# A change to a kernel

A Trainium2 kernel in raw Bass for eight cores. Each change is traced through the code before it is run; then its result is given, and at the end why.

## The inputs

From the reference program:

~~~python
kernel_name = 'mk_seq_postln_d1_jaxref_1024_abcb57'
def setup_inputs(seed: int = 0):
    np.random.seed(seed)
    _w = jnp.asarray
    def _L0_attn_setup():
        import jax, jax.numpy as jnp
        import numpy as np
        NUM_HEADS = 16
        HIDDEN = 1024
        ATTN_DIM = 64
        HEAD_OUT = 64
        OUT_DIM = 1024
        BATCH, SEQ = (2, 2048)
        def _split_heads(y, h):
            b, s, _ = y.shape
            return y.reshape(b, s, h, -1).transpose(0, 2, 1, 3)
        key = jax.random.key(seed)
        ks = jax.random.split(key, 9)
        s_in = 1.0 / np.sqrt(HIDDEN)
        s_o = 1.0 / np.sqrt(NUM_HEADS * HEAD_OUT)
        return {'x': jax.random.normal(ks[0], (BATCH, SEQ, HIDDEN), dtype=jnp.float32), 'Wq': jax.random.uniform(ks[1], (HIDDEN, NUM_HEADS * ATTN_DIM), jnp.float32, -s_in, s_in), 'bq': jax.random.uniform(ks[2], (NUM_HEADS * ATTN_DIM,), jnp.float32, -s_in, s_in), 'Wk': jax.random.uniform(ks[3], (HIDDEN, NUM_HEADS * ATTN_DIM), jnp.float32, -s_in, s_in), 'bk': jax.random.uniform(ks[4], (NUM_HEADS * ATTN_DIM,), jnp.float32, -s_in, s_in), 'Wv': jax.random.uniform(ks[5], (HIDDEN, NUM_HEADS * HEAD_OUT), jnp.float32, -s_in, s_in), 'bv': jax.random.uniform(ks[6], (HIDDEN, NUM_HEADS * HEAD_OUT)[1:], jnp.float32, -s_in, s_in), 'Wo': jax.random.uniform(ks[7], (NUM_HEADS * HEAD_OUT, OUT_DIM), jnp.float32, -s_o, s_o), 'bo': jax.random.uniform(ks[8], (OUT_DIM,), jnp.float32, -s_o, s_o)}
    _L0_attn_in = _L0_attn_setup()
    def _L0_ffn_setup():
        import jax, jax.numpy as jnp
        import numpy as np
        N_EMBD = 1024
        N_STATE = 4096
        key = jax.random.key(seed)
        k_x, k_w1, k_b1, k_w2, k_b2 = jax.random.split(key, 5)
        x = jax.random.normal(k_x, (4, 2048, N_EMBD), dtype=jnp.float32)
        w1 = jax.random.normal(k_w1, (N_EMBD, N_STATE), dtype=jnp.float32) * (1.0 / np.sqrt(N_EMBD))
        b1 = jax.random.normal(k_b1, (N_STATE,), dtype=jnp.float32) * 0.02
        w2 = jax.random.normal(k_w2, (N_STATE, N_EMBD), dtype=jnp.float32) * (1.0 / np.sqrt(N_STATE))
        b2 = jax.random.normal(k_b2, (N_EMBD,), dtype=jnp.float32) * 0.02
        return {'x': x, 'w1': w1, 'b1': b1, 'w2': w2, 'b2': b2}
    _L0_ffn_in = _L0_ffn_setup()
    _d = {
        "L0_attn_x": _L0_attn_in["x"],
        "L0_attn_Wq": _L0_attn_in["Wq"],
        "L0_attn_bq": _L0_attn_in["bq"],
        "L0_attn_Wk": _L0_attn_in["Wk"],
        "L0_attn_bk": _L0_attn_in["bk"],
        "L0_attn_Wv": _L0_attn_in["Wv"],
        "L0_attn_bv": _L0_attn_in["bv"],
        "L0_attn_Wo": _L0_attn_in["Wo"],
        "L0_attn_bo": _L0_attn_in["bo"],
        "L0_ffn_w1": _L0_ffn_in["w1"],
        "L0_ffn_b1": _L0_ffn_in["b1"],
        "L0_ffn_w2": _L0_ffn_in["w2"],
        "L0_ffn_b2": _L0_ffn_in["b2"],
    }
    _x0 = _d["L0_attn_x"]
    _d["L0_attn_x"] = jax.random.normal(jax.random.fold_in(jax.random.key(seed), 1), (8, 4096, 1024), dtype=_x0.dtype)
    del _x0
    return _d
~~~

## The kernel

This version passes the check below. Parts that the changes do not touch are left out, as marked.

~~~python
import numpy as np
from contextlib import ExitStack
import concourse.bass as bass
import concourse.mybir as mybir
from concourse.bass_utils import run_bass_kernel_spmd
F32 = mybir.dt.float32
BF16 = mybir.dt.bfloat16
AF = mybir.ActivationFunctionType
ALU = mybir.AluOpType
AXX = mybir.AxisListType.X
S = 4096
E = 1024
NP = 8
NQ = 8
NHC = 32
NDS = 16
ND = NQ * NP * NDS
NES = 8
NW = 10
NWB = 96
VW = 32 * 192
LAG = 4
EPS = 1e-5
SCALE = 0.125
U_D, U_T, U_F1, U_F2, U_END = 64, 128, 144, 400, 592
QUOTA = [4] * 36 + [0] + [4] * 48 + [64, 4, 4, 28] + [4] * 39
L_GELU = (85, 88)
START = 4
KG = 7 * 8
NG = 52
G_D, G_T, G_F1, G_F2 = 8, 10, 14, 46
CUM = [sum(QUOTA[:i + 1]) for i in range(len(QUOTA))]
ROWS = {"lo": slice(0, 64), "hi": slice(64, 128), "all": slice(0, 128)}
def due(u):
    return next((i for i, c in enumerate(CUM) if c >= u), len(QUOTA))
def slot(u):
    l = due(u)
    return 5 * l + 1 + min(u - 1 - (CUM[l - 1] if l else 0), 3)
def split(J):
    if J >= ND or J % NDS == 0:
        return False
    if J < 2 * KG - 2:
        return True
    if J < 128 + START:
        return False
    l = (J - START) % 128
    if J < 256 + START and U_D < CUM[l] <= U_T:
        return False
    return QUOTA[l] == 4 and not U_T < CUM[l] <= U_F1
def group(pq, gi):
    return KG + NG * pq + gi - (2 if pq or gi >= G_D else 0)
def f2_place(pq, q4):
    if q4 < 3:
        return pq, U_F2 + 64 * q4, G_F2 + 2 * q4
    if pq < NQ - 1:
        return pq + 1, U_D, G_D
    return pq, U_END, NG
def f2_group(pq, q4, ab):
    b, _, gi = f2_place(pq, q4)
    return group(b, gi + ab)
def rs_index(pq, which, tp):
    if which == 0:
        return 4 * pq + tp - (1 if pq else 0)
    return 4 * pq + 2 if tp == 0 else min(4 * pq + 5, 4 * NQ - 1)
def f2_order():
    seq = [(0, h) for h in range(LAG)]
    for h in range(LAG, NHC, 2):
        seq += [(1, h - LAG), (1, h - LAG + 1), (0, h), (0, h + 1)]
    return seq + [(1, h) for h in range(NHC - LAG, NHC)]
F2_SEQ = f2_order()
F2_ENDS = (F2_SEQ.index((0, NHC - 1)) + 1, 64)
def fill_bank(J, i):
    if J < 2 * KG - 2:
        return (J // 2 + 1) % 2
    l = (J - START) % 128
    u = CUM[l - 1] + i
    if u < U_D:
        return (u // 8) % 2
    if u < U_T:
        return F2_SEQ[u - U_D][0]
    if u < U_F2:
        return (G_F1 + (u - U_F1) // 8) % 2
    return F2_SEQ[(u - U_F2) % 64][0]
def same_bank(J0, J1):
    return bool({fill_bank(J0, 2), fill_bank(J0, 3)} & {fill_bank(J1, 0), fill_bank(J1, 1)})
CHUNKS = ([("x", 0, i) for i in range(2)] + [("q", 0, i) for i in range(4)]
          + [("v", 0, i) for i in range(4)] + [("x", st, i) for st in (1, 2, 3) for i in range(2)]
          + [("k", 0, i) for i in range(4)] + [("x", st, i) for st in (4, 5, 6, 7) for i in range(2)])
ACT_CASTS = {-1: (0, 2), 1: (4,), 3: (6,), 5: (8,), 7: (10,), 9: (12,), 11: (14,), 13: (16,),
             15: (18,), 17: (20,), 19: (22,), 21: (24,), 23: (26,)}
DVE_CASTS = {-1: (1, 3, 5, 7), 1: (9,), 4: (11,), 7: (13,), 9: (15,), 11: (17,), 13: (19,),
             15: (21,), 17: (23,), 19: (25,), 21: (27,)}
NST = 4
def build():
    nc = bass.Bass("TRN2", target_bir_lowering=False)
    def dram_in(name, shape):
        return nc.dram_tensor(name, shape, F32, kind="ExternalInput").ap()
# ... lines 98 to 106 left out
    bo_d = dram_in("bo", [1, E])
    w1_d = dram_in("w1", [NHC * 128, 1024])
    b1_d = dram_in("b1", [128, NHC])
    w2_d = dram_in("w2", [2 * 16 * 128, 1024])
    b2_d = dram_in("b2", [1, E])
    id_d = dram_in("idm", [128, 128])
    y_d = nc.dram_tensor("y", [S, E], F32, kind="ExternalOutput").ap()
    def scratch(name, shape):
        return nc.dram_tensor(name, shape, BF16, kind="Internal").ap()
    q_d = scratch("q_scr", [NQ * 128, S])
    k_d = scratch("k_scr", [NP * 128, S])
    v_d = scratch("v_scr", [NP * 128, VW])
    w1s_d = scratch("w1_scr", [NHC * 128, 1024])
    w2s_d = scratch("w2_scr", [2 * 16 * 128, 1024])
    with ExitStack() as st0:
        def SB(*a):
            return st0.enter_context(nc.sbuf_tensor(*a))
        def PS(*a):
            return st0.enter_context(nc.psum_tensor(*a))
        def sem(name):
            return st0.enter_context(nc.semaphore(name))
        ld_c, ld_id = sem("ld_c"), sem("ld_id")
        ld_st = [sem(f"ld_st{i}") for i in range(NST)]
        act_cast, dve_cast = sem("act_cast"), sem("dve_cast")
# ... lines 131 to 136 left out
        pe_q, act_q = sem("pe_q"), sem("act_q")
        pe_v, dve_v = sem("pe_v"), sem("dve_v")
        pe_kap, dve_kap = sem("pe_kap"), sem("dve_kap")
        pe_k0, dve_k0 = sem("pe_k0"), sem("dve_k0")
        ld_k = [sem("ld_k0"), sem("ld_k1")]
        ld_v = [sem("ld_v0"), sem("ld_v1")]
        ld_q = [sem(f"ld_q{i}") for i in range(NP)]
        pe_s, act_exp = sem("pe_s"), sem("act_exp")
        pe_pv, pe_o, pe_lo = sem("pe_pv"), sem("pe_o"), sem("pe_lo")
        pe_hi = sem("pe_hi")
        dve_raw, dve_dd = sem("dve_raw"), sem("dve_dd")
        dve_rc, dve_norm = sem("dve_rc"), sem("dve_norm")
        pe_fill, dve_fill = sem("pe_fill"), sem("dve_fill")
        ld_h = [sem("ld_h0"), sem("ld_h1")]
        gp_bo, gp_b2 = sem("gp_bo"), sem("gp_b2")
        dve_st, dve_agg, act_ln, act_rs = sem("dve_st"), sem("dve_agg"), sem("act_ln"), sem("act_rs")
        dve_h1b, gp_h1, dve_y = sem("dve_h1b"), sem("gp_h1"), sem("dve_y")
        ld_w = [sem(f"ld_w{i}") for i in range(NW)]
        pe_w2, act_gelu = sem("pe_w2"), sem("act_gelu")
        out_y = [sem("out_y0"), sem("out_y1")]
        eps_pp = SB("eps_pp", [128, 1], F32)
        idb = SB("idb", [128, 128], BF16)
        bq_pp = SB("bq_pp", [128, 8], F32)
        bk_pp = SB("bk_pp", [128, 8], F32)
        kap_pp = SB("kap_pp", [128, 8], F32)
        b1_pp = SB("b1_pp", [128, NHC], F32)
        xpart = SB("xpart", [128, NQ * 8], F32)
        xmean = SB("xmean", [128, 8], F32)
        xmean_b = SB("xmean_b", [128, 8], BF16)
        st_sb = SB("st_sb", [128, 8 * 12], F32)
        mv_sb = SB("mv_sb", [128, 8 * 2], F32)
        lnv_sb = SB("lnv_sb", [128, 8], F32)
        rs_sb = SB("rs_sb", [128, 8], F32)
        bo_bc = SB("bo_bc", [128, E], F32)
        b2_bc = SB("b2_bc", [128, E], F32)
        q_sb = SB("q_sb", [128, NP * 512], BF16)
        with ExitStack() as stA:
            def SBA(*a):
                return stA.enter_context(nc.sbuf_tensor(*a))
# ... lines 176 to 191 left out
        h_sb = [[SB(f"h_sb{i}_{t}", [128, E], F32) for t in range(4)] for i in range(2)]
        h1b_sb = [SB(f"h1b_sb{i}", [128, E], BF16) for i in range(2)]
        h1T_sb = SB("h1T_sb", [128, 8 * 512], BF16)
        hT_sb = SB("hT_sb", [128, NHC * 512], BF16)
        w_sb = w_lo + [SB(f"w_sb{i}", [128, 1024], BF16) for i in range(6, NW)]
        ps_s = [PS("ps_s0", [128, 1024], F32), PS("ps_s1", [128, 1024], F32)]
        ps_od = [PS("ps_od0", [128, 512], F32), PS("ps_od1", [128, 512], F32)]
        pf = [PS("pf0", [128, 512], F32), PS("pf1", [128, 512], F32)]
        qbank = [ps_s[i // 2][:, (i % 2) * 512:(i % 2 + 1) * 512] for i in range(4)]
        vbank = [ps_od[0], ps_od[1], pf[0], pf[1]]
        def block_starts(J):
            if J >= 128 + START and (J - START) % 128 == 0:
                return J // 128 - 1
            return None
        def cast_views(i):
            kind, st, n = CHUNKS[i]
            if kind == "x":
                c0 = st * 4096 + n * 2048
                return xT[:, c0:c0 + 2048], xst[i % NST][:]
            dst = {"q": wq_sb, "k": wk_sb, "v": wv_sb}[kind]
            return (bass.AP(dst, n * 256, [[8 * E, 128], [E, 8], [1, 256]]),
                    bass.AP(xst[i % NST], 0, [[2048, 128], [256, 8], [1, 256]]))
        def wait_chunk(e, kind, st, n):
            i = CHUNKS.index((kind, st, n))
            e.wait_ge((act_cast, dve_cast)[i % 2], i // 2 + 1)
# ... lines 217 to 279 left out
        def pe_part(J, part):
            if split(J):
                return part
            return "all" if part == "lo" else None
        def pe_mm(e, out, lhsT, rhs, part, start, stop):
            r = ROWS[part]
            if part == "all":
                return e.matmul(out, lhsT, rhs, start=start, stop=stop)
            return e.matmul(out, lhsT[r, :], rhs[r, :], start=start and part == "hi",
                            stop=stop and part == "lo", tile_position=(r.start, 0))
        def pe_kproj(e, J, part, i):
# ... lines 291 to 296 left out
            if cc == 0 and n >= 2 and part != "lo":
                e.wait_ge(dve_fill, n - 1)
            m = pe_mm(e, pf[n % 2][:],
                      wk_sb[:, cc * E + p * 128: cc * E + (p + 1) * 128],
                      xT[:, (st * 8 + cc) * 512:(st * 8 + cc + 1) * 512],
                      part, cc == 0, cc == 7)
            if cc == 7 and part != "hi":
                m.then_inc(pe_fill, 1)
        def pe_scores(e, g):
            pair, kc = g // 32, g % 32
            qc, p = pair // NP, pair % NP
            if kc == 0:
# ... lines 309 to 311 left out
                elif p:
                    e.wait_ge(dve_fill, 8 * p)
            for hh in range(2):
                m = e.matmul(ps_s[g % 2][:, hh * 512:(hh + 1) * 512],
# ... lines 316 to 321 left out
        def pe_values(e, j, part, i):
# ... lines 323 to 325 left out
            kc = g % 32
            if part != "hi":
                if j == ND - 1 and i == 0:
                    e.wait_ge(act_exp, 2 * ND)
# ... lines 330 to 339 left out
            else:
                m = e.matmul(ps_od[hh][:], vals, probs, start=(kc == 0 and part == "lo"),
                             stop=(kc == 31 and part == "hi"), tile_position=(r.start, 0))
            if part == "lo" and i % 2:
                m.then_inc(pe_lo, 1)
            elif part == "hi" and i == 1:
                m.then_inc(pe_hi, 1)
            elif part != "lo" and i == 3:
# ... lines 348 to 350 left out
            return m
        def pe_bank(e, n):
            e.wait_ge(dve_fill, n - 1)
        def pe_f2_waits(e, pq, q4, i):
            for ab, hc in F2_SEQ[i:i + 4]:
                n = NWB * pq + NHC + q4 * 16 + hc // 2
                if hc == 0:
                    pe_bank(e, f2_group(pq, q4, ab))
                if ab == 0 and hc % 2 == 0:
                    e.wait_ge(ld_w[n % NW], 16 * (n // NW + 1))
                if q4 == 0 and ab == 0 and hc in (0, 24):
                    e.wait_ge(act_gelu, 2 * pq + 1 + hc // 24)
        def pe_f2(e, pq, q4, which, k):
            b, u0, g0 = f2_place(pq, q4)
            tp = q4 // 2
            for i, (ab, hc) in enumerate(F2_SEQ):
                u = u0 + i + 1
                part = pe_part(128 * (b + 1) + START + due(u), which)
                while k < 5 * due(u):
                    yield
                    k += 1
                if part in ("hi", "all") and i % 4 == 0:
                    pe_f2_waits(e, pq, q4, i)
                while k < slot(u):
                    yield
                    k += 1
                if part is None:
                    continue
                n = NWB * pq + NHC + q4 * 16 + hc // 2
                t0 = hc * 512 + (2 * tp + ab) * 128
                m = pe_mm(e, pf[ab][:], hT_sb[:, t0:t0 + 128],
                          w_sb[n % NW][:, (hc % 2) * 512:(hc % 2 + 1) * 512],
                          part, hc == 0, hc == NHC - 1)
                if part != "hi":
                    if hc == NHC - 1:
                        m.then_inc(pe_fill, 1)
                    elif ab == 1 and hc % 2 == 1:
                        m.then_inc(pe_w2, 1)
            return k
        def pe_post(e, pq, which):
            k = 0
            for tt in range(4):
                for half in range(2):
                    gi = tt * 2 + half
                    for cc in range(8):
                        u = gi * 8 + cc + 1
                        part = pe_part(128 * (pq + 1) + START + due(u), which)
                        while k < 5 * due(u):
                            yield
                            k += 1
                        if part in ("hi", "all") and cc == 0:
                            pe_bank(e, group(pq, gi))
                            if gi == 0:
                                e.wait_ge(ld_wo, 16)
                                e.wait_ge(dve_norm, 2 * NP * (pq + 1))
                        while k < slot(u):
                            yield
                            k += 1
                        if part is None:
                            continue
                        m = pe_mm(e, pf[gi % 2][:],
                                  o_sb[pq % 2][:, cc * 512 + tt * 128: cc * 512 + (tt + 1) * 128],
                                  wo_sb[:, cc * E + half * 512: cc * E + (half + 1) * 512],
                                  part, cc == 0, cc == 7)
                        if part != "hi" and cc == 7:
                            m.then_inc(pe_fill, 1)
            if pq:
                k = yield from pe_f2(e, pq - 1, 3, which, k)
            for tt in range(4):
                gi = G_T + tt
                while k < slot(U_T + 4 * tt + 4):
                    yield
                    k += 1
                if which == "hi":
                    continue
                pe_bank(e, group(pq, gi))
                e.wait_ge(dve_h1b, 4 * pq + tt + 1)
                if pq == 0 and tt == 0:
                    e.wait_ge(ld_id, 16)
                tb = pf[gi % 2][:].bitcast(BF16)
                for cc in range(8):
                    m = e.transpose(tb[:, cc * 128:(cc + 1) * 128],
                                    h1b_sb[tt % 2][:, cc * 128:(cc + 1) * 128], idb[:])
                m.then_inc(pe_fill, 1)
            for hc in range(NHC):
                gi = G_F1 + hc
                n = NWB * pq + hc
                for cc in range(8):
                    u = U_F1 + hc * 8 + cc + 1
                    part = pe_part(128 * (pq + 1) + START + due(u), which)
                    while k < 5 * due(u):
                        yield
                        k += 1
                    if part in ("hi", "all") and cc == 0:
                        pe_bank(e, group(pq, gi))
                        e.wait_ge(ld_w[n % NW], 16 * (n // NW + 1))
                        if hc == 0:
                            e.wait_ge(dve_fill, group(pq, G_F1))
                    while k < slot(u):
                        yield
                        k += 1
                    if part is None:
                        continue
                    m = pe_mm(e, pf[gi % 2][:], w_sb[n % NW][:, cc * 128:(cc + 1) * 128],
                              h1T_sb[:, cc * 512:(cc + 1) * 512], part, cc == 0, cc == 7)
                    if part != "hi" and cc == 7:
                        m.then_inc(pe_fill, 1)
            for q4 in range(3):
                k = yield from pe_f2(e, pq, q4, which, k)
            if pq == NQ - 1:
                yield from pe_f2(e, pq, 3, which, k)
        def pe_program(e):
            pe_stage_a(e)
            first, second = [], []
            n = 0
            for J in range(ND + 1):
                pq = block_starts(J - 1)
                if pq is not None:
                    second.append(pe_post(e, pq, "lo"))
                for post in second:
# ... lines 471 to 474 left out
                for i in range(4):
                    if values and i % 2 == 0:
                        m = pe_values(e, J - 2, "hi", i)
                        late = i == 2 or same_bank(J - 1, J - 1)
                        m.wait_op(pe_lo, 2 * n if late else 2 * n - 1, "sem-ge")
# ... lines 480 to 483 left out
                    if values and i % 2:
                        pe_values(e, J - 2, "hi", i)
                pq = block_starts(J)
                if pq is not None:
                    first.append(pe_post(e, pq, "hi"))
                for post in first:
                    next(post, None)
# ... lines 491 to 493 left out
                for i in range(4):
# ... lines 495 to 501 left out
                    if J < 2 * KG - 2:
                        pe_kproj(e, J, "hi", i)
                    for post in first:
                        next(post, None)
# ... lines 506 to 511 left out
        def act_casts(e, n):
            for i in ACT_CASTS.get(n, ()):
                dst, src = cast_views(i)
                e.wait_ge(ld_st[i % NST], 16 * (i // NST + 1))
                e.activation(dst, src, AF.Copy).then_inc(act_cast, 1)
# ... lines 517 to 529 left out
        def act_exps(e, g):
            if g == 0:
                e.wait_ge(v_out[0], 64)
                e.wait_ge(v_out[1], 64)
            if g >= NES:
                e.wait_ge(pe_pv, (g - NES) // 2 + 1)
            e.activation(es_sb[g % NES][:], ps_s[g % 2][:], AF.Exp, scale=SCALE,
                         ).wait_op(pe_s, g + 1, "sem-ge").then_inc(act_exp, 1)
        def act_rstd(e, pq, which, tp):
            n = rs_index(pq, which, tp)
            c = which * 4 + tp * 2
            e.wait_ge(dve_agg, 2 * (n + 1))
            e.activation(lnv_sb[:, c:c + 2], bass.AP(mv_sb, 2 * c + 1, [[16, 128], [2, 2]]),
                         AF.Ln, bias=eps_pp[:, 0:1]).then_inc(act_ln, 1)
            e.wait_ge(act_ln, n + 1)
            e.activation(rs_sb[:, c:c + 2], lnv_sb[:, c:c + 2], AF.Exp,
                         scale=-0.5).then_inc(act_rs, 1)
        def act_post(e, pq):
            l = 0
            for tp in range(2):
                while l < due(32 * (tp + 1)) + 4:
                    yield
                    l += 1
                act_rstd(e, pq, 0, tp)
            if pq:
                while l < due(U_T) + 4:
                    yield
                    l += 1
                act_rstd(e, pq - 1, 1, 1)
            while l < L_GELU[0]:
                yield
                l += 1
            e.wait_ge(dve_fill, group(pq, G_F1 + 24))
            e.activation(hT_sb[:, 0:24 * 512], hT_sb[:, 0:24 * 512], AF.Gelu).then_inc(act_gelu, 1)
            while l < L_GELU[1]:
                yield
                l += 1
            e.wait_ge(dve_fill, group(pq, G_F1 + 32))
            e.activation(hT_sb[:, 24 * 512:], hT_sb[:, 24 * 512:], AF.Gelu).then_inc(act_gelu, 1)
            while l < due(U_F2 + 128) + 2:
                yield
                l += 1
            act_rstd(e, pq, 1, 0)
            if pq == NQ - 1:
                act_rstd(e, pq, 1, 1)
        def act_program(e):
            act_stage_a(e)
            posts = []
            for J in range(ND + 1):
                if J < ND:
                    act_exps(e, 2 * J)
                pq = block_starts(J - 1)
                if pq is not None:
                    posts.append(act_post(e, pq))
                for post in posts:
# ... lines 585 to 590 left out
        def dve_casts(e, n):
            for i in DVE_CASTS.get(n, ()):
                dst, src = cast_views(i)
                e.wait_ge(ld_st[i % NST], 16 * (i // NST + 1))
                e.tensor_copy(dst, src).then_inc(dve_cast, 1)
        def dve_sums(e, st):
            wait_chunk(e, "x", st, 0)
            wait_chunk(e, "x", st, 1)
            e.reduce_sum(xpart[:, st * 8:(st + 1) * 8],
                         bass.AP(xT, st * 4096, [[NQ * 4096, 128], [512, 8], [1, 512]]),
                         axis=AXX).then_inc(dve_xsum, 1)
            if st == NQ - 1:
                e.wait_ge(dve_xsum, NQ)
                e.reduce_sum(xmean[:], bass.AP(xpart, 0, [[NQ * 8, 128], [1, 8], [8, NQ]]),
                             axis=AXX).then_inc(dve_mean, 1)
                e.wait_ge(dve_mean, 1)
                e.tensor_scalar(xmean_b[:], xmean[:], 1.0 / S, None,
                                ALU.mult).then_inc(dve_mean, 1)
        def dve_stage_a(e):
            e.memset(eps_pp[:], EPS).then_inc(dve_const, 1)
            for i in range(2):
                e.memset(bass.AP(vst[i], 64, [[VW, 128], [192, 32], [1, 64]]), 1.0).then_inc(dve_const, 1)
            dve_casts(e, -1)
            e.wait_ge(ld_c, 16 * 6)
            for st in range(NQ):
                if st >= 2:
                    e.wait_ge(v_out[st % 2], 16 * (st // 2))
                for half in range(2):
                    for j in range(4):
                        n = st * 8 + half * 4 + j
                        e.wait_ge(pe_v, n + 1)
                        e.tensor_tensor(
                            bass.AP(vst[st % 2], half * 4 * 768 + j * 192,
                                    [[VW, 128], [768, 4], [128, 2], [1, 64]]),
                            bass.AP(vbank[n % 4], 0, [[512, 128], [128, 4], [64, 2], [1, 64]]),
                            bass.AP(bv_bc, half * 512, [[E, 128], [128, 4], [64, 2], [1, 64]]),
                            ALU.add).then_inc(dve_v, 1)
                        dve_casts(e, n)
# ... lines 629 to 638 left out
        def dve_kproj(e, n):
            p, st = n // 8 + 1, n % 8
            if p >= 2 and st == 0:
                e.wait_ge(k_out[p % 2], 16 * (p // 2))
            e.wait_ge(pe_fill, n + 1)
            e.tensor_scalar(k_sb[p % 2][:, st * 512:(st + 1) * 512], pf[n % 2][:],
                            bk_pp[:, p:p + 1], kap_pp[:, p:p + 1],
                            ALU.add, ALU.subtract).then_inc(dve_fill, 1)
        def dve_normalize(e, J):
            pair, dj = J // NDS - 1, J % NDS
# ... lines 649 to 666 left out
            if dj == 2:
                if qc >= 2 and p == 0:
                    e.wait_ge(pe_fill, group(qc - 2, 7) + 1)
                e.wait_ge(dve_rc, 2 * (pair + 1))
                for hh in range(2):
                    rows = slice(64 * hh, 64 * hh + 64)
                    e.tensor_tensor(o_sb[qc % 2][rows, p * 512:(p + 1) * 512], raw_sb[hh][rows, :],
                                    dd_sb[rows, :], ALU.mult).then_inc(dve_norm, 1)
        def dve_stats(e, pq, which, tt, half):
            h = h_sb[pq % 2][tt]
            c0 = (which * 4 + tt) * 12 + half * 6
            e.bn_stats(st_sb[:, c0:c0 + 6], h[:, half * 512:(half + 1) * 512]).then_inc(dve_st, 1)
        def dve_mean_var(e, pq, which, tt):
            c = which * 4 + tt
            e.bn_aggr(mv_sb[:, 2 * c:2 * c + 2], st_sb[:, c * 12:(c + 1) * 12]).then_inc(dve_agg, 1)
        def dve_apply(e, pq, which, tt):
            c = which * 4 + tt
            h = h_sb[pq % 2][tt]
            e.wait_ge(act_rs, rs_index(pq, which, tt // 2) + 1)
            if which == 0 and tt >= 2:
                e.wait_ge(pe_fill, group(pq, G_T + tt - 2) + 1)
            dst, signal = (h, dve_y) if which else (h1b_sb[tt % 2], dve_h1b)
            e.tensor_scalar(dst[:], h[:], mv_sb[:, 2 * c:2 * c + 1], rs_sb[:, c:c + 1],
                            ALU.subtract, ALU.mult).then_inc(signal, 1)
        def dve_transposed(e, pq, tt):
            gi = G_T + tt
            e.wait_ge(pe_fill, group(pq, gi) + 1)
            e.tensor_copy(bass.AP(h1T_sb, tt * 128, [[4096, 128], [512, 8], [1, 128]]),
                          pf[gi % 2][:].bitcast(BF16).rearrange("p (c t) -> p c t", c=8),
                          ).then_inc(dve_fill, 1)
        def dve_f2(e, pq, q4, nst, l):
            b, u0, g0 = f2_place(pq, q4)
            half = q4 % 2
            cols = slice(half * 512, (half + 1) * 512)
            for ab in range(2):
                tt = 2 * (q4 // 2) + ab
                h = h_sb[pq % 2][tt]
                n = group(b, g0 + ab)
                while l < due(u0 + F2_ENDS[ab]):
                    yield
                    l += 1
                e.wait_ge(pe_fill, n + 1)
                e.wait_ge(gp_b2, 4 * pq + tt + 1)
                e.tensor_tensor(h[:, cols], pf[ab][:], h[:, cols], ALU.add).then_inc(dve_fill, 1)
                e.wait_ge(dve_fill, n + 1)
                dve_stats(e, pq, 1, tt, half)
                nst += 1
                if half:
                    e.wait_ge(dve_st, nst)
                    dve_mean_var(e, pq, 1, tt)
            return nst, l
        def dve_post(e, pq):
            h = h_sb[pq % 2]
            l = 0
            nst = 16 * pq - (2 if pq else 0)
            for tt in range(4):
                for half in range(2):
                    gi = 2 * tt + half
                    n = group(pq, gi)
                    cols = slice(half * 512, (half + 1) * 512)
                    while l < due(8 * gi + 8):
                        yield
                        l += 1
                    e.wait_ge(pe_fill, n + 1)
                    e.wait_ge(gp_bo, 4 * pq + tt + 1)
                    e.tensor_tensor(h[tt][:, cols], pf[gi % 2][:], h[tt][:, cols],
                                    ALU.add).then_inc(dve_fill, 1)
                    e.wait_ge(dve_fill, n + 1)
                    dve_stats(e, pq, 0, tt, half)
                nst += 2
                e.wait_ge(dve_st, nst)
                dve_mean_var(e, pq, 0, tt)
            for tt in range(2):
                while l < due(U_D) + 2 + tt:
                    yield
                    l += 1
                dve_apply(e, pq, 0, tt)
            if pq:
                nst, l = yield from dve_f2(e, pq - 1, 3, nst, l)
            for tt in range(4):
                while l < due(U_T + 4 * tt + 4):
                    yield
                    l += 1
                dve_transposed(e, pq, tt)
                if tt < 2:
                    dve_apply(e, pq, 0, tt + 2)
            for hc in range(NHC):
                n = group(pq, G_F1 + hc)
                while l < due(U_F1 + 8 * hc + 8):
                    yield
                    l += 1
                e.wait_ge(pe_fill, n + 1)
                e.tensor_scalar(hT_sb[:, hc * 512:(hc + 1) * 512], pf[hc % 2][:],
                                b1_pp[:, hc:hc + 1], None, ALU.add).then_inc(dve_fill, 1)
                if pq and hc in (1, 2):
                    dve_apply(e, pq - 1, 1, hc + 1)
            nst, l = yield from dve_f2(e, pq, 0, nst, l)
            nst, l = yield from dve_f2(e, pq, 1, nst, l)
            for tt in range(2):
                while l < due(U_F2 + 128) + 3 + tt:
                    yield
                    l += 1
                dve_apply(e, pq, 1, tt)
            nst, l = yield from dve_f2(e, pq, 2, nst, l)
            if pq == NQ - 1:
                yield from dve_f2(e, pq, 3, nst, l)
                for tt in (2, 3):
                    dve_apply(e, pq, 1, tt)
        def dve_program(e):
            dve_stage_a(e)
            posts = []
            for J in range(ND + 3):
# ... lines 779 to 781 left out
                pq = block_starts(J - 1)
                if pq is not None:
                    posts.append(dve_post(e, pq))
                for post in posts:
# ... lines 786 to 789 left out
        def sp_stage_a(e):
            for i, (kind, st, n) in enumerate(CHUNKS):
# ... lines 792 to 796 left out
                else:
                    w = {"q": wq_d, "k": wk_d, "v": wv_d}[kind]
                    src = bass.AP(w.tensor, n * 256, [[E, 128], [128 * E, 8], [1, 256]])
                    dst = bass.AP(xst[i % NST], 0, [[2048, 128], [256, 8], [1, 256]])
                e.dma_start(dst, src).then_inc(ld_st[i % NST], 16)
                if i == 3:
                    sp_constants(e)
        def sp_constants(e):
            for src, dst in ((bq_d, bq_pp), (bk_d, bk_pp), (b1_d, b1_pp)):
                e.dma_start(dst[:], src).then_inc(ld_c, 16)
            for src, dst in ((bv_d, bv_bc), (bo_d, bo_bc), (b2_d, b2_bc)):
                e.dma_start(dst[:], bass.AP(src.tensor, 0, [[0, 128], [1, E]])).then_inc(ld_c, 16)
        def sp_load_v(e, pair):
            b = pair % 2
            if pair == 0:
                e.wait_ge(v_out[0], 64)
                e.wait_ge(v_out[1], 64)
                e.wait_ge(q_out[0], 16 * 3)
            if pair == 1:
                e.wait_ge(q_out[1], 16 * 4)
            p = pair % NP
            e.dma_start(v_sb[b][:], v_d[p * 128:(p + 1) * 128, :]).then_inc(ld_v[b], 16)
        def sp_attention(e, J):
            pair = J // NDS
            qc, p = pair // NP, pair % NP
            if J % NDS == 0:
                if pair:
                    e.wait_ge(pe_pv, NDS * pair)
                if qc == 0:
                    if p:
                        e.wait_ge(dve_fill, 8 * p)
                    else:
                        e.wait_ge(dve_k0, 8)
# ... lines 830 to 833 left out
                    if pair + 1 >= NP:
                        e.wait_ge(k_out[p1 % 2], 16 * (p1 // 2 + 1))
                        e.dma_start(k_sb[p1 % 2][:], k_d[p1 * 128:(p1 + 1) * 128, :]).then_inc(ld_k[p1 % 2], 16)
                if 1 <= pair and (pair - 1) // NP + 1 < NQ:
                    qn, p0 = (pair - 1) // NP + 1, (pair - 1) % NP
                    e.dma_start(q_sb[:, p0 * 512:(p0 + 1) * 512],
                                q_d[qn * 128:(qn + 1) * 128, p0 * 512:(p0 + 1) * 512],
                                ).then_inc(ld_q[p0], 16)
            if J % 128 == 113:
                if qc == 0:
                    e.wait_ge(pe_fill, KG)
                if qc >= 2:
                    e.wait_ge(out_y[qc % 2], 64 * (qc // 2))
                for tt in range(4):
                    t0 = qc * 512 + tt * 128
                    e.dma_start(h_sb[qc % 2][tt][:], x_d[t0:t0 + 128, :]).then_inc(ld_h[qc % 2], 16)
        def sp_post(e, pq):
            l = 0
            places = [(pq, 0, due(U_F2 + 128) + 4), (pq, 1, due(U_F2 + 128) + 5)]
            if pq:
                places = [(pq - 1, 2, due(U_F1 + 16) + 4), (pq - 1, 3, due(U_F1 + 24) + 4)] + places
            if pq == NQ - 1:
                places += [(pq, 2, 128), (pq, 3, 128)]
            for b, tt, place in places:
                while l < place:
                    yield
                    l += 1
                e.wait_ge(dve_y, 4 * b + tt + 1)
                t0 = b * 512 + tt * 128
                e.dma_start(y_d[t0:t0 + 128, :], h_sb[b % 2][tt][:]).then_inc(out_y[b % 2], 16)
        def sp_program(e):
            sp_stage_a(e)
            sp_load_v(e, 0)
            posts = []
            for J in range(ND + 1):
                if J < ND:
                    sp_attention(e, J)
                pq = block_starts(J - 1)
                if pq is not None:
                    posts.append(sp_post(e, pq))
                for post in posts:
# ... lines 875 to 880 left out
        def gp_store_q(e, st):
            e.wait_ge(act_q, 8 * (st + 1))
            e.dma_start(q_d[st * 128:(st + 1) * 128, :], qst[st % 2][:]).then_inc(q_out[st % 2], 16)
        def gp_stage_a(e):
            e.dma_start(idb[:], id_d).then_inc(ld_id, 16)
            for st in range(NQ):
                if 1 <= st < NQ - 1:
                    gp_store_q(e, st)
                e.wait_ge(dve_v, 8 * (st + 1))
                e.dma_start(
                    bass.AP(v_d.tensor, st * 768, [[VW, 128], [128 * VW, NP], [1, 768]]),
                    bass.AP(vst[st % 2], 0, [[VW, 128], [768, NP], [1, 768]]),
                ).then_inc(v_out[st % 2], 16)
            gp_store_q(e, NQ - 1)
            e.wait_ge(pe_q, 64)
            e.dma_start(bass.AP(wo_sb, 0, [[8 * E, 128], [E, 8], [1, E]]),
                        bass.AP(wo_d.tensor, 0, [[E, 128], [128 * E, 8], [1, E]]),
                        ).then_inc(ld_wo, 16)
        def gp_cast(e, i):
            src, dst, signal = (w1_d, w1s_d, cast_w1) if i < 16 else (w2_d, w2s_d, cast_w2)
            r0 = (i % 16) * 256
            e.dma_start(dst[r0:r0 + 256, :], src[r0:r0 + 256, :]).then_inc(signal, 16)
        def gp_load_w(e, n):
            if n >= NW:
                pq, c = (n - NW) // NWB, (n - NW) % NWB
                q4, i = (c - NHC) // 16, (c - NHC) % 16
                if c < NHC:
                    e.wait_ge(pe_fill, group(pq, G_F1 + c) + 1)
                elif i == 15:
                    e.wait_ge(pe_fill, f2_group(pq, q4, 1) + 1)
                else:
                    e.wait_ge(pe_w2, 15 * (4 * pq + q4) + i + 1)
            c = n % NWB
            if c < NHC:
                src = w1s_d[c * 128:(c + 1) * 128, :]
            else:
                row = (((c - NHC) // 16) % 2) * 16 + (c - NHC) % 16
                src = w2s_d[row * 128:(row + 1) * 128, :]
            e.dma_start(w_sb[n % NW][:], src).then_inc(ld_w[n % NW], 16)
        def load_due(n):
            if n < NW:
                return 0
            pq, c = (n - NW) // NWB, (n - NW) % NWB
            if c < NHC:
                return due(U_F1 + 8 * c + 8)
            q4, i = (c - NHC) // 16, (c - NHC) % 16
            return due(f2_place(pq, q4)[1] + F2_SEQ.index((1, 2 * i + 1)) + 1)
        def gp_add_bo(e, pq, tt):
            e.wait_ge(ld_h[pq % 2], 64 * (pq // 2 + 1))
            h = h_sb[pq % 2][tt]
            e.tensor_tensor(h[:], h[:], bo_bc[:], ALU.add).then_inc(gp_bo, 1)
        def gp_residual(e, pq, tt):
            h = h_sb[pq % 2][tt]
            n = 4 * pq + tt + 1
            e.wait_ge(dve_h1b, n)
            e.tensor_scalar(h[:], h[:], mv_sb[:, 2 * tt:2 * tt + 1], rs_sb[:, tt:tt + 1],
                            ALU.subtract, ALU.mult).then_inc(gp_h1, 1)
            e.wait_ge(gp_h1, n)
            e.tensor_tensor(h[:], h[:], b2_bc[:], ALU.add).then_inc(gp_b2, 1)
        def gp_post(e, pq):
            n = NWB * pq - 16 + NW if pq else 0
            end = NWB * (pq + 1) - (0 if pq == NQ - 1 else 16 - NW)
            for l in range(len(QUOTA)):
                while n < end and load_due(n) <= l:
                    gp_load_w(e, n)
                    n += 1
                for tt in range(4):
                    if l == (19, 22, 36, 39)[tt]:
                        gp_residual(e, pq, tt)
                yield
            while n < end:
                gp_load_w(e, n)
                n += 1
        def gp_program(e):
            gp_stage_a(e)
            e.wait_ge(ld_c, 16 * 6)
            posts = []
            for J in range(ND + 1):
                if J < 96 and J % 3 == 0:
                    gp_cast(e, J // 3)
                    e.wait_ge(pe_pv, J + 1)
                if J == 120:
                    e.wait_ge(cast_w1, 16 * 16)
                    e.wait_ge(cast_w2, 16 * 16)
                if J < ND and 121 <= J % 128 <= 124:
                    gp_add_bo(e, J // 128, J % 128 - 121)
                pq = block_starts(J - 1)
                if pq is not None:
                    posts.append(gp_post(e, pq))
                for post in posts:
# ... lines 971 to 976 left out
            def _(eng):
                pe_program(eng)
            @block.scalar
            def _(eng):
                act_program(eng)
            @block.vector
            def _(eng):
                dve_program(eng)
            @block.sync
            def _(eng):
                sp_program(eng)
            @block.gpsimd
            def _(eng):
                gp_program(eng)
    return nc
_ID = np.eye(128, dtype=np.float32)
def kernel(L0_attn_x, L0_attn_Wq, L0_attn_bq, L0_attn_Wk, L0_attn_bk,
# ... lines 994 to 999 left out
    xt = lambda a: f(a.reshape(NQ, 512, 8, 128).transpose(0, 3, 2, 1).reshape(NQ * 128, 4096))
    w1 = f(f(L0_ffn_w1).reshape(8, 128, NHC, 128).transpose(2, 1, 0, 3).reshape(NHC * 128, 1024))
    w2 = f(f(L0_ffn_w2).reshape(16, 2, 128, 2, 512).transpose(3, 0, 2, 1, 4).reshape(32 * 128, 1024))
    nc = build()
# ... lines 1004 to 1014 left out
~~~

## The check

Each version is built for the chip and then run in the instruction-level simulator with its race detector on. The run must end, and the outputs must be finite and agree with the reference within bounds. A version can fail by a data race, a semaphore race, a deadlock, NaN or inf, wrong values, a read of memory that it has not written, or a refusal by the build. The simulator fills memory that was never written with NaN and refuses most reads of bytes that still belong to an earlier tile. The race detector takes semaphore waits and drains, with what follows from them, as order. Queue order serves between TensorE's matmuls and transposes, except in the row-tile case below; on another engine it does not order a compute instruction's write after an earlier compute instruction's read, whatever the distance. It also counts as data races, when nothing orders them, two engines on one PSUM bank and 32-partition quadrant, reads included; two matmuls from different row tiles of one tiling mode into one bank and quadrant; and two Pool instructions in which different Q7 cores both read or both write the same 16 partitions, the cores being counted from each operand's start partition. A wait on an engine's compute instruction covers its earlier compute instructions. Most reads of SBUF or PSUM bytes last written under another tensor's name are refused, padding included.

## Change 1, to the kernel above

~~~diff
--- before.py
+++ after.py
@@ -22,13 +22,13 @@
 LAG = 4
 EPS = 1e-5
 SCALE = 0.125
-U_D, U_T, U_F1, U_F2, U_END = 64, 128, 144, 400, 592
-QUOTA = [4] * 36 + [0] + [4] * 48 + [64, 4, 4, 28] + [4] * 39
+U_D, U_F1, U_F2, U_END = 64, 128, 384, 576
+QUOTA = [4] * 32 + [0] * 3 + [4] * 50 + [56, 4, 4, 28] + [4] * 39
 L_GELU = (85, 88)
 START = 4
 KG = 7 * 8
-NG = 52
-G_D, G_T, G_F1, G_F2 = 8, 10, 14, 46
+NG = 48
+G_D, G_F1, G_F2 = 8, 10, 42
 CUM = [sum(QUOTA[:i + 1]) for i in range(len(QUOTA))]
 ROWS = {"lo": slice(0, 64), "hi": slice(64, 128), "all": slice(0, 128)}
 def due(u):
@@ -44,9 +44,9 @@
     if J < 128 + START:
         return False
     l = (J - START) % 128
-    if J < 256 + START and U_D < CUM[l] <= U_T:
+    if J < 256 + START and U_D < CUM[l] <= U_F1:
         return False
-    return QUOTA[l] == 4 and not U_T < CUM[l] <= U_F1
+    return QUOTA[l] == 4
 def group(pq, gi):
     return KG + NG * pq + gi - (2 if pq or gi >= G_D else 0)
 def f2_place(pq, q4):
@@ -76,7 +76,7 @@
     u = CUM[l - 1] + i
     if u < U_D:
         return (u // 8) % 2
-    if u < U_T:
+    if u < U_F1:
         return F2_SEQ[u - U_D][0]
     if u < U_F2:
         return (G_F1 + (u - U_F1) // 8) % 2
@@ -152,6 +152,7 @@
         dve_st, dve_agg, act_ln, act_rs = sem("dve_st"), sem("dve_agg"), sem("act_ln"), sem("act_rs")
         dve_h1b, gp_h1, dve_y = sem("dve_h1b"), sem("gp_h1"), sem("dve_y")
         ld_w = [sem(f"ld_w{i}") for i in range(NW)]
+        ld_t = [sem("ld_t0"), sem("ld_t1")]
         pe_w2, act_gelu = sem("pe_w2"), sem("act_gelu")
         out_y = [sem("out_y0"), sem("out_y1")]
         eps_pp = SB("eps_pp", [128, 1], F32)
@@ -416,22 +417,6 @@
                             m.then_inc(pe_fill, 1)
             if pq:
                 k = yield from pe_f2(e, pq - 1, 3, which, k)
-            for tt in range(4):
-                gi = G_T + tt
-                while k < slot(U_T + 4 * tt + 4):
-                    yield
-                    k += 1
-                if which == "hi":
-                    continue
-                pe_bank(e, group(pq, gi))
-                e.wait_ge(dve_h1b, 4 * pq + tt + 1)
-                if pq == 0 and tt == 0:
-                    e.wait_ge(ld_id, 16)
-                tb = pf[gi % 2][:].bitcast(BF16)
-                for cc in range(8):
-                    m = e.transpose(tb[:, cc * 128:(cc + 1) * 128],
-                                    h1b_sb[tt % 2][:, cc * 128:(cc + 1) * 128], idb[:])
-                m.then_inc(pe_fill, 1)
             for hc in range(NHC):
                 gi = G_F1 + hc
                 n = NWB * pq + hc
@@ -445,7 +430,8 @@
                         pe_bank(e, group(pq, gi))
                         e.wait_ge(ld_w[n % NW], 16 * (n // NW + 1))
                         if hc == 0:
-                            e.wait_ge(dve_fill, group(pq, G_F1))
+                            e.wait_ge(ld_t[0], 32 * (pq + 1))
+                            e.wait_ge(ld_t[1], 32 * (pq + 1))
                     while k < slot(u):
                         yield
                         k += 1
@@ -552,7 +538,7 @@
                     l += 1
                 act_rstd(e, pq, 0, tp)
             if pq:
-                while l < due(U_T) + 4:
+                while l < due(U_F1) + 4:
                     yield
                     l += 1
                 act_rstd(e, pq - 1, 1, 1)
@@ -684,16 +670,10 @@
             h = h_sb[pq % 2][tt]
             e.wait_ge(act_rs, rs_index(pq, which, tt // 2) + 1)
             if which == 0 and tt >= 2:
-                e.wait_ge(pe_fill, group(pq, G_T + tt - 2) + 1)
+                e.wait_ge(ld_t[tt % 2], 16 * (2 * pq + 1))
             dst, signal = (h, dve_y) if which else (h1b_sb[tt % 2], dve_h1b)
             e.tensor_scalar(dst[:], h[:], mv_sb[:, 2 * c:2 * c + 1], rs_sb[:, c:c + 1],
                             ALU.subtract, ALU.mult).then_inc(signal, 1)
-        def dve_transposed(e, pq, tt):
-            gi = G_T + tt
-            e.wait_ge(pe_fill, group(pq, gi) + 1)
-            e.tensor_copy(bass.AP(h1T_sb, tt * 128, [[4096, 128], [512, 8], [1, 128]]),
-                          pf[gi % 2][:].bitcast(BF16).rearrange("p (c t) -> p c t", c=8),
-                          ).then_inc(dve_fill, 1)
         def dve_f2(e, pq, q4, nst, l):
             b, u0, g0 = f2_place(pq, q4)
             half = q4 % 2
@@ -736,20 +716,13 @@
                 nst += 2
                 e.wait_ge(dve_st, nst)
                 dve_mean_var(e, pq, 0, tt)
-            for tt in range(2):
-                while l < due(U_D) + 2 + tt:
+            for tt in range(4):
+                while l < due(U_D) + (2, 3, 10, 13)[tt]:
                     yield
                     l += 1
                 dve_apply(e, pq, 0, tt)
             if pq:
                 nst, l = yield from dve_f2(e, pq - 1, 3, nst, l)
-            for tt in range(4):
-                while l < due(U_T + 4 * tt + 4):
-                    yield
-                    l += 1
-                dve_transposed(e, pq, tt)
-                if tt < 2:
-                    dve_apply(e, pq, 0, tt + 2)
             for hc in range(NHC):
                 n = group(pq, G_F1 + hc)
                 while l < due(U_F1 + 8 * hc + 8):
@@ -849,6 +822,15 @@
                     e.dma_start(h_sb[qc % 2][tt][:], x_d[t0:t0 + 128, :]).then_inc(ld_h[qc % 2], 16)
         def sp_post(e, pq):
             l = 0
+            for tt in range(4):
+                while l < due(U_D) + (3, 4, 11, 14)[tt]:
+                    yield
+                    l += 1
+                e.wait_ge(dve_h1b, 4 * pq + tt + 1)
+                if pq and tt == 0:
+                    e.wait_ge(pe_fill, group(pq - 1, G_F1 + NHC - 1) + 1)
+                e.dma_start_transpose(bass.AP(h1T_sb, tt * 128, [[4096, 128], [512, 8], [1, 128]]),
+                                      h1b_sb[tt % 2][:]).then_inc(ld_t[tt % 2], 16)
             places = [(pq, 0, due(U_F2 + 128) + 4), (pq, 1, due(U_F2 + 128) + 5)]
             if pq:
                 places = [(pq - 1, 2, due(U_F1 + 16) + 4), (pq - 1, 3, due(U_F1 + 24) + 4)] + places
@@ -945,7 +927,7 @@
                     gp_load_w(e, n)
                     n += 1
                 for tt in range(4):
-                    if l == (19, 22, 36, 39)[tt]:
+                    if l == (19, 22, 31, 36)[tt]:
                         gp_residual(e, pq, tt)
                 yield
             while n < end:
~~~

### Trace

1. Diff hunks in order.
 - Constants: `U_T`, `G_T` go; `U_F1, U_F2, U_END` become 128, 384, 576; `NG` 48, `G_F1` 10; `QUOTA` is respread.
 - `split` and `fill_bank`: the transpose span disappears.
 - `ld_t[0..1]`: new semaphores.
 - `pe_post`: PE transposes from `h1b_sb` into `pf` are removed; F1's first matmul waits on `ld_t`.
 - `act_post`: the place of `act_rstd(pq - 1, 1, 1)` uses `U_F1`.
 - `dve_apply`: tt >= 2 waits on `ld_t`; `dve_transposed` is removed; all four applies are now in one loop, at l = due(64) + (2, 3, 10, 13).
 - `sp_post`: four `dma_start_transpose` calls from `h1b_sb` to `h1T_sb`.
 - `gp_post`: residual places become (19, 22, 31, 36).

2. Does `QUOTA` agree with the unit marks? 32 fours give 128, three zeros, 50 fours give 328 at index 84, then 56 gives 384 at index 85, then 4, 4, 28 give 420, then 39 fours give 576. The length is 32+3+50+4+39 = 128. F1 needs 32*8 = 256 units: 128 to 384. F2 needs 192: 384 to 576. The marks close exactly.

3. Do group numbers match the order of `dve_fill` and `pe_fill`? For pq = 0: gi 0..7 are 56..63; `G_F1` = 10 gives 56+10-2 = 64, following directly since pq = 0 has no D groups. F1 ends at 95; f2 groups 42..47 give 96..101. For pq = 1: 56+48-2 = 102, contiguous. D groups are 110 and 111, F1 starts at 112. The last block places q4 = 3 at gi 48, 49. No gap. Offsets are even, so bank parity is kept: `pf[gi % 2]` with gi = 10 is bank 0.

4. Is a bank overwritten before it is drained at D to F1? hc 0, pq = 1: `pe_bank(112)` waits `dve_fill >= 111`, covering group 110, bank 0. hc 1 waits for 112, covering group 111, bank 1. Both drained.

5. Removed waits. `dve_fill >= group(pq, G_F1)` ordered h1T's fill before F1; the `ld_t` waits replace it. Waits on `dve_h1b` and `ld_id` fed the PE transposes only; nothing printed now reads `idb`. `pe_fill` for a transposed group guarded h1b reuse; `ld_t` replaces it.

6. Is h1b reuse ordered within a block? tt = 2, pq = 0 waits `ld_t[0] >= 16`, the tt = 0 transpose. For pq = 3: 16*7 = 112, with 96 from earlier blocks and 16 from tt = 0. tt = 3 is the same on `ld_t[1]`. Across blocks, tt = 0 of pq+1 overwrites `h1b_sb[0]`, last read by the tt = 2 transpose of pq, with no direct wait. DVE in block pq waited `pe_fill` for F1, and PE had waited `ld_t[0] >= 32 * (pq + 1)` before F1. That chain closes it, for slot 1 too.

7. Can different increments meet one `ld_t` wait? The tt = 2 DMA issues after `dve_h1b >= 4*pq + 3`, which follows DVE's wait for tt = 0 in full, so two transposes on one semaphore are never in flight together. The next block's tt = 0 issues after `pe_fill >= group(pq - 1, G_F1 + NHC - 1) + 1`, after PE's wait for both semaphores. tt = 1 sits behind it on the same issuing queue. Every value has one meaning; 16 each satisfies the full-increment rule in the Trainium skill's DMA page.

8. Is `h1T_sb` overwritten while F1 still reads it? The same `pe_fill` wait names hc 31 of the earlier block; the increment is on its last matmul, and matmuls complete in program order. For pq = 0 bytes may have belonged to stage A tensors. SP reaches this after `dve_h1b >= 1`, which follows DVE's waits on `pe_fill` groups past KG; SP itself waited `v_out` and `q_out`. Allocation lines 176 to 191 are left out, so exact overlap is unseen, but the stage A readers in view are covered.

9. Is the transpose legal and right? Source [128, 1024] bf16 in SBUF, destination SBUF, issued from SP: the Trainium skill's DMA page asks for HWDGE, 2-byte elements, partitions a multiple of 16, 32-byte alignment. Start is tt*256 bytes, chunk step 1024 bytes. The access pattern has partitions in dim 0, then 8 chunks, then 128 tokens. F1 reads `h1T_sb[:, cc*512 ...]` as features cc*128+p by tokens, the layout expected from out[p, c, t] = in[t, c*128+p]. How the builder takes a 3-D destination is not printed; the shape has 128*8*128 elements on both sides. Four transposes write all 4096 columns. Only SP transposes and no collective appears, so the two-stream corruption does not arise.

10. Does anything wait in a circle? due(64) = 15: DVE applies at 17, 18, 25, 28; SP at 18, 19, 26, 29. ACT's `act_rstd` at 7+4 = 11 and 15+4 = 19 precedes its users. DVE apply of tt = 2 needs SP's place 18, before SP blocks on tt = 2 at 26. `dve_f2(pq-1, 3)` sits at due(124) = 30 and due(128) = 31, after all applies. F1's wait is at l = 35. In a sequential tail GP at l = 36 loads weights first, waiting for F1 hc 0, which needs no residual; tt = 3's `gp_b2` is needed only by q4 = 2. No cycle.

11. Does `act_rs` numbering hold? Block 1: indices 3, 4, then (0,1,1) at 5, then 6. Index 5 needs `dve_agg >= 12`: 6 from block 0, 4 then 2 in block 1. Correct. ACT does it at 31+4 = 35; DVE needs it at hc 1, due(144) = 38; SP stores at 42.

12. Gelu: at l = 85 it needs groups up to hc 23, unit 320, index 82. hc 24 may now write `hT_sb` earlier, but outside columns 0:24*512. Second gelu at 88 waits for all 32; (0, 24) sits at f2 unit 47, index 91.

13. Row tiles: split runs through l = 31, the zeros 32 to 34 are unsplit, F1 is split from 35. The old kernel went split, unsplit, zero, split too; the `pe_lo` waits count split blocks only. Lines 471 to 511 are partly out, but the arithmetic seen depends only on `split` and `fill_bank`, which agree: CUM[34] = 128 gives bank 0, hc 0's bank.

14. gp_residual waits `dve_h1b` before rewriting h, so the earlier places 31 and 36 remain behind DVE's reads. `rs_sb` and `mv_sb` reuse stays behind `gp_b2`, waited by q4 = 2 in the same block.

15. Weighing: no fault was found. The riskiest new access is the SP transpose into `h1T_sb`, closed by the `pe_fill` wait on the earlier block and PE's `ld_t` waits; the residual doubt is the builder's treatment of the 3-D transpose destination. The forecast is a pass.

Verdict before the run: it passes the check (chance of passing: 77 in 100).

### Result

The version passed the check. It also gave the right result on a Trainium2 chip.

## Why change 1 passed

A near version failed with a semaphore race:

~~~text
SemaphoreRace: DVE (I-28218) waits for semaphore $173 ld_t >= 16, which can be met by SP (I-30541) (incremented it to 16) and also by SP (I-30543) (incremented it to 32): on hardware the wait may pass after either.
~~~

From that version to this one:

~~~diff
--- before.py
+++ after.py
@@ -153,5 +153,5 @@
         dve_h1b, gp_h1, dve_y = sem("dve_h1b"), sem("gp_h1"), sem("dve_y")
         ld_w = [sem(f"ld_w{i}") for i in range(NW)]
-        ld_t = sem("ld_t")
+        ld_t = [sem("ld_t0"), sem("ld_t1")]
         pe_w2, act_gelu = sem("pe_w2"), sem("act_gelu")
         out_y = [sem("out_y0"), sem("out_y1")]
@@ -431,5 +431,6 @@
                         e.wait_ge(ld_w[n % NW], 16 * (n // NW + 1))
                         if hc == 0:
-                            e.wait_ge(ld_t, 64 * (pq + 1))
+                            e.wait_ge(ld_t[0], 32 * (pq + 1))
+                            e.wait_ge(ld_t[1], 32 * (pq + 1))
                     while k < slot(u):
                         yield
@@ -670,5 +671,5 @@
             e.wait_ge(act_rs, rs_index(pq, which, tt // 2) + 1)
             if which == 0 and tt >= 2:
-                e.wait_ge(ld_t, 64 * pq + 16 * (tt - 1))
+                e.wait_ge(ld_t[tt % 2], 16 * (2 * pq + 1))
             dst, signal = (h, dve_y) if which else (h1b_sb[tt % 2], dve_h1b)
             e.tensor_scalar(dst[:], h[:], mv_sb[:, 2 * c:2 * c + 1], rs_sb[:, c:c + 1],
@@ -830,5 +831,5 @@
                     e.wait_ge(pe_fill, group(pq - 1, G_F1 + NHC - 1) + 1)
                 e.dma_start_transpose(bass.AP(h1T_sb, tt * 128, [[4096, 128], [512, 8], [1, 128]]),
-                                      h1b_sb[tt % 2][:]).then_inc(ld_t, 16)
+                                      h1b_sb[tt % 2][:]).then_inc(ld_t[tt % 2], 16)
             places = [(pq, 0, due(U_F2 + 128) + 4), (pq, 1, due(U_F2 + 128) + 5)]
             if pq:
~~~

The easiest place to break was the guard on `h1b_sb` reuse, which moved from a PE count to DMA completions. `dve_apply` for tt = 2 overwrites `h1b_sb[0]` and must know that the tt = 0 transpose has finished reading it. SP may have the tt = 0 and tt = 1 transposes in flight together, since `dve_apply` for tt = 0 and tt = 1 needs no transpose.

In the near version both raise one semaphore, and the wait is `e.wait_ge(ld_t, 64 * pq + 16 * (tt - 1))`, which is 16 for pq = 0, tt = 2. The message says that value "can be met by SP (I-30541)" and "also by SP (I-30543)": the tt = 0 and tt = 1 transposes, the only two that SP can issue before this wait passes. The DMA skill page gives the rule: completion is not FIFO per issuing engine, and two DMAs in flight on one semaphore can fill each other's count.

Here `ld_t[tt % 2]` splits them by slot. On `ld_t[0]` the tt = 2 transpose issues only after `e.wait_ge(dve_h1b, 4 * pq + tt + 1)`, which follows DVE's wait for tt = 0, so 16 names one DMA. `ld_t[1]` works alike. Across blocks, SP's `pe_fill` wait stands behind PE's `e.wait_ge(ld_t[0], 32 * (pq + 1))` and its twin.

The trace in hindsight. The forecast was right, and step 7 decided it: never two transposes in flight on one semaphore; step 6 adds the slot reuse. Recounted: at pq = 3 the tt = 2 wait is 16 * 7 = 112, of which 96 are from three earlier blocks; groups 64, 95, 96 to 101, 102 and 112 hold; `QUOTA` has 128 entries summing to 576; `due(64)` is 15, `due(128)` 31; `act_rs` index 5 needs 12.

Two steps are too broad, without harm to the argument. Step 13 says that split runs through l = 31, but in the first block `split` is already off from l = 16 to 34 (`J < 256 + START`), and it is off wherever `J % NDS == 0`. Step 10 says that the `gp_b2` count for tt = 3 is needed only by q4 = 2, but q4 = 3 waits for it too, later.

Steps 8, 9 and 13 rested partly on left-out lines or the builder. The result settles step 9's doubt, that the transpose with a three-dimensional destination is accepted and right, on the chip too, and step 8's about earlier bytes for the checker.

To carry over. When DMA transposes replace engine work and their completions guard a reused buffer, check that no two that may be in flight together raise one semaphore that is waited on at a count that takes in only one of them.
